# A change to a kernel

A Trainium2 kernel in Tile. Each change is traced through the code before it is run; then its result is given, and at the end why.

## The inputs

From the reference program:

~~~python
kernel_name = 'mk_adj_preln_d1_adj_64_e09971'
def setup_inputs(seed: int = 0):
    np.random.seed(seed)
    _w = jnp.asarray
    def _rec_inputs():
        import jax
        import jax.numpy as jnp
        _gk = jax.random.key(seed)
        x = -0.001547 + 1.001 * jax.random.normal(jax.random.fold_in(_gk, 1), (16, 1024, 64), jnp.float32)
        _a = jax.random.bernoulli(jax.random.fold_in(_gk, 2), 0.00390625, (16, 1024, 1024))
        _a = jnp.logical_or(_a, jnp.swapaxes(_a, -1, -2))
        _a = jnp.logical_or(_a, jnp.eye(1024, dtype=bool))
        _af = _a.astype(jnp.float32)
        adj = _af
        _nm = jnp.ones((16, 1024), dtype=bool)
        nodemask = _nm
        return x, adj, nodemask
    x, adj, nodemask = _rec_inputs()
    def _L0_gnn_setup():
        import jax, jax.numpy as jnp
        import numpy as np
        B, N, C, H = (8, 512, 64, 128)
        T, K = (10, 2)
        TAUS = (0.25, 0.5, 0.75)
        WTS = (0.25, 0.5, 0.25)
        EPS_GIN = 0.0
        AVG_DEG = 32.0
        key = jax.random.key(seed)
        ks = jax.random.split(key, 6)
        x = jax.random.normal(ks[0], (B, N, C), jnp.float32)
        u = jax.random.uniform(ks[1], (B, N, N))
        a = u < AVG_DEG / N
        adj = jnp.maximum(a, jnp.swapaxes(a, 1, 2)).astype(jnp.float32)
        mask = jax.random.bernoulli(ks[2], 0.9, (B, N))
        W1 = jax.random.normal(ks[3], (C, H), jnp.float32) / np.float32(np.sqrt(C))
        b1 = jnp.zeros((H,), jnp.float32)
        W2 = jax.random.normal(ks[4], (H, C), jnp.float32) / np.float32(np.sqrt(H))
        b2 = jnp.zeros((C,), jnp.float32)
        return {'x': x, 'adj': adj, 'mask': mask, 'W1': W1, 'b1': b1, 'W2': W2, 'b2': b2}
    _L0_gnn_all = _L0_gnn_setup()
    _L0_gnn_in = {k: v for k, v in _L0_gnn_all.items() if k in ('W1', 'b1', 'W2', 'b2', )}
    del _L0_gnn_all
    return {
        "x": x,
        "adj": adj,
        "nodemask": nodemask,
        "L0_gnn_W1": _L0_gnn_in["W1"],
        "L0_gnn_b1": _L0_gnn_in["b1"],
        "L0_gnn_W2": _L0_gnn_in["W2"],
        "L0_gnn_b2": _L0_gnn_in["b2"],
    }
~~~

## The kernel

This version passes the check below. Parts that the changes do not touch are left out, as marked.

~~~python
from contextlib import ExitStack
from itertools import chain
import concourse.bass as bass
import concourse.tile as tile
from concourse import mybir
from concourse._compat import with_exitstack
F32 = mybir.dt.float32
F16 = mybir.dt.float16
BF16 = mybir.dt.bfloat16
FP8 = mybir.dt.float8e4
FP8W = mybir.dt.float8e5
I32 = mybir.dt.int32
# ... lines 13 to 15 left out
OP = mybir.AluOpType
AX = mybir.AxisListType
P = 128
N = 1024
C = 64
H = 128
NT = N // P
HALF = 512
# ... lines 24 to 26 left out
NB = 32
NSEL = 6
FIELDS = ((0, 11), (11, 11), (22, 10))
CAP = 24
# ... lines 31 to 47 stand in the diff
    tc: tile.TileContext,
    x: bass.AP,
    adj: bass.AP,
    nodemask: bass.AP,
# ... lines 52 to 55 left out
    cbf: bass.AP,
    cf32: bass.AP,
    ci32: bass.AP,
    out: bass.AP,
):
    nc = tc.nc
    B = x.shape[0]
    assert B % 2 == 0 and x.shape[1:] == (N, C)
    cst = ctx.enter_context(tc.tile_pool(name="cst", bufs=1))
    wk = ctx.enter_context(tc.tile_pool(name="wk", bufs=2))
    psum = ctx.enter_context(tc.tile_pool(name="psum", bufs=1, space=bass.MemoryType.PSUM))
    dram = ctx.enter_context(tc.tile_pool(name="dram", bufs=2, space=bass.MemoryType.DRAM))
    kb = cst.tile([P, BF_AT], BF16, name="kb")
    nc.sync.dma_start(out=kb, in_=cbf[:, :BF_AT])
    kf = cst.tile([P, F32_AT], F32, name="kf")
# ... lines 71 to 73 left out
    (ident16, diff, same, fld0, fld1, fld2, prefix, magic, ones) = (
        kb[:, n * P:(n + 1) * P] for n in range(9)
    )
    fields = (fld0, fld1, fld2)
    iq = kb[:, 9 * P:10 * P]
    ident32 = kf[:, 0:P]
    pick = kf[:, P:P + 124]
    shift = ki[:, 0:1]
    one_i = ki[:, 1:2]
    iota_i = wk.tile([P, N], I32, name="iota_i", tag="skey", bufs=2)
    nc.gpsimd.iota(iota_i, pattern=[[1, N]], base=0, channel_multiplier=0)
    iota = cst.tile([P, N], F16, name="iota")
    nc.vector.tensor_copy(iota, iota_i)
    w1 = cst.tile([C, H], F32, name="w1")
    nc.sync.dma_start(out=w1, in_=W1)
    w2 = cst.tile([H, C], F32, name="w2")
    nc.sync.dma_start(out=w2, in_=W2)
    b1c = cst.tile([H, 1], F32, name="b1c")
    nc.sync.dma_start(out=b1c, in_=b1[:, None])
    b2r = cst.tile([1, C], F32, name="b2r")
    nc.sync.dma_start(out=b2r, in_=b2[None, :])
    ones_r = cst.tile([1, P], F32, name="ones_r")
# ... lines 96 to 108 left out
    def prep_pair(pr):
        xt = wk.tile([P, NT, 2, C], F32, name="xt")
# ... lines 111 to 114 left out
        rows = xt.rearrange("p t b c -> p (t b) c")
# ... lines 116 to 126 left out
        nc.scalar.activation(var, var, AF.Sqrt, bias=eps, scale=1.0 / C)
# ... lines 128 to 134 left out
        for half in range(2):
            tp = psum.tile([P, 4, P], F32, name="tp", tag="pk", bufs=2)
# ... lines 137 to 156 left out
        key, idx = ht, iota
        for s, pairs in exchanges():
# ... lines 159 to 179 left out
        rest = key
# ... lines 181 to 189 left out
        key = wk.tile([P, N], F32, name="kp", tag="skey", bufs=2)
        nc.vector.scalar_tensor_tensor(key, idx, float(N), iota, OP.mult, OP.add)
        yield
        for s, pairs in exchanges():
# ... lines 194 to 204 left out
        for half in range(2):
            tp = psum.tile([P, 4, P], F32, name="tp", tag="pk", bufs=2)
# ... lines 207 to 220 left out
            at = wk.tile([P, N], F32, name="at")
            nc.sync.dma_start(out=at, in_=at_batch(adj, b).rearrange("o n m -> (o n) m")[t * P:(t + 1) * P, :])
            ne = wk.tile([P, N], BF16, name="ne")
# ... lines 224 to 229 left out
            rk = wk.tile([P, N], F16, name="rk")
# ... lines 231 to 238 left out
            first = wk.tile([P, 1], F32, name="first")
# ... lines 240 to 264 left out
        for n, (lo, bits) in enumerate(FIELDS):
# ... lines 266 to 278 left out
    def main(b, background):
# ... lines 280 to 290 left out
        coef = wk.tile([P, 2, NSEL, HALF], BF16, name="coef", bufs=1)
        for half in range(2):
# ... lines 293 to 296 left out
            last = wk.tile([P, HALF], F32, name="last", bufs=1)
# ... lines 298 to 302 left out
                lo = wk.tile([P, HALF], I32, name="lo", tag="qi", bufs=2)
# ... lines 304 to 309 left out
        agg = []
        for half in range(2):
# ... lines 312 to 367 left out
            at = psum.tile([P, HALF], F32, name="place")
# ... lines 369 to 387 left out
        st = {}
# ... lines 389 to 409 left out
        res = wk.tile([P, NT, C], F32, name="res")
        for half in range(2):
            o = wk.tile([C, HALF], F32, name="o", bufs=1)
            nc.scalar.copy(o, agg[half])
            hp = psum.tile([P, HALF], F32, name="hp", tag="pk", bufs=2)
            nc.tensor.matmul(hp, w1, o, start=True, stop=True)
            h1 = wk.tile([P, HALF], F32, name="h1", bufs=1)
            nc.scalar.activation(h1, hp, AF.Relu, bias=b1c)
            yp = psum.tile([P, 4, C], F32, name="yp", tag="pk", bufs=2)
# ... lines 419 to 426 left out
    def drain(gen):
        for _ in gen:
            pass
    with tc.For_i(0, B, 2) as first:
        first_b.append(first)
        drain(prep_pair(0))
        for b in range(2):
            drain(prep_batch(b))
            main(b, iter(()))
@with_exitstack
def list_layer(
# ... lines 438 to 446 left out
    cbf: bass.AP,
    cf32: bass.AP,
    out: bass.AP,
    flag: bass.AP,
):
    nc = tc.nc
    B = x.shape[0]
    assert x.shape[1:] == (N, C)
    cst = ctx.enter_context(tc.tile_pool(name="cst", bufs=1))
# ... lines 456 to 471 stand in the diff
    nc.gpsimd.iota(iota_i, pattern=[[1, N]], base=0, channel_multiplier=0)
    iota = cst.tile([P, N], F16, name="iota")
    nc.vector.tensor_copy(iota, iota_i)
    w1 = cst.tile([P, H], F32, name="w1")
    for n in range(2):
        nc.sync.dma_start(out=w1[n * C:(n + 1) * C], in_=W1)
    w2 = cst.tile([H, C], F32, name="w2")
    nc.sync.dma_start(out=w2, in_=W2)
    b1c = cst.tile([H, 1], F32, name="b1c")
    nc.sync.dma_start(out=b1c, in_=b1[:, None])
    b2r = cst.tile([1, C], F32, name="b2r")
    nc.sync.dma_start(out=b2r, in_=b2[None, :])
    ones_r = cst.tile([1, P], F32, name="ones_r")
    nc.vector.memset(ones_r, 1.0)
    eps = cst.tile([P, 1], F32, name="eps")
    nc.vector.memset(eps, EPS)
    quarter = cst.tile([P, 1], F32, name="quarter")
    nc.vector.memset(quarter, 0.25)
    mask = cst.tile([P, B, NT], F32, name="mask")
# ... lines 491 to 503 stand in the diff
        for t in range(NT):
            at = wk.tile([P, N], F32, name="at", bufs=2)
            nc.sync.dma_start(out=at, in_=adj[b, t * P:(t + 1) * P, :])
# ... lines 507 to 513 stand in the diff
                        tp[:, s], sg[:, m * P:(m + 1) * P], ident16, start=(s == 0), stop=(s == 3 and t // 4 != n),
                        skip_group_check=True,
                    )
                if t // 4 == n:
                    nc.tensor.matmul(tp[:, t % 4], minus16, ident16, start=False, stop=True, skip_group_check=True)
                nc.scalar.activation(
# ... lines 520 to 531 stand in the diff
        nc.vector.tensor_scalar(many, nb, 10.0, None, OP.is_gt)
        nc.vector.tensor_scalar(sk, sk, 1, None, OP.logical_shift_right)
        nc.vector.tensor_tensor(many, many, mask[:, b], OP.mult)
        bias = wk.tile([P, NT], F32, name="bias")
        nc.vector.tensor_scalar(bias, sk, -1.5, -2047.0, OP.mult, OP.add)
        half = wk.tile([P, NT], F32, name="half")
        nc.vector.tensor_scalar(half, sk, 0.5, 1.0, OP.mult, OP.add)
        nc.vector.tensor_tensor(half, half, many, OP.mult)
        nc.vector.tensor_scalar(half, half, 1.0, None, OP.subtract)
        nbs[b] = bias, half
        yield 1.4
# ... lines 543 to 569 stand in the diff
    def keep(b):
        ne, rem = neT.pop(b), rems.pop(b)
        for t in range(NT):
# ... lines 573 to 579 stand in the diff
                    at = (4 * n + s) * P
                    nc.tensor.matmul(kp[:, s], rem[:, t, at:at + P], minus, start=False, stop=(s == 3))
                nc.scalar.activation(kept[:, 4 * n:4 * n + 4], kp, AF.Relu, saturate=False)
            code = psum.tile([P, NT, 33], F32, name="code", tag="code", bufs=2)
            for s in range(NT):
                nc.tensor.matmul(
                    code[:, s], kept[:, s], nibble, start=(s == 0), stop=(s == NT - 1), skip_group_check=True
                )
            nc.scalar.copy(pack[:, t, :KEYS], code.rearrange("p s k -> p (s k)"))
            yield 0.1
    def order(b):
        num = wk.tile([P, NT], F32, name="num")
        nc.vector.tensor_reduce(num, pack[:, :, :KEYS].rearrange("p t (s k) -> p t s k", k=33)[:, :, :, 32], AX.X, OP.add)
        nc.vector.tensor_scalar(over[:, 0, b], num, float(CAP - 1), None, OP.subtract)
        nc.vector.tensor_scalar(num, num, float(CAP - 1), None, OP.min)
        shape = [P, NT, CAP]
# ... lines 596 to 601 left out
        ps = psum.tile([P, NT + 1, CAP], F32, name="ps", tag="misc")
        for t in range(NT):
            nc.tensor.matmul(
                ps, ones16, more[:, t:t + 1].to_broadcast([P, NT + 1, CAP]), start=(t == 0), stop=False
            )
        for t in range(NT - 1):
            nc.tensor.matmul(
                ps[:, t + 1:NT], ones16, same[:, t:t + 1].to_broadcast([P, NT - 1 - t, CAP]),
                start=False, stop=False,
            )
        nc.tensor.matmul(ps[:, :NT], before16, same, start=False, stop=True)
        at = wk.tile(shape, F32, name="at_e", bufs=1)
# ... lines 614 to 620 stand in the diff
        numP = wk.tile([P, NT], F32, name="numP")
# ... lines 622 to 627 stand in the diff
            nc.vector.tensor_scalar(perm[:, t], iota, place_f[:, t:t + 1], None, OP.is_equal)
            yield 0.45
        perms[b] = perm, numP
# ... lines 631 to 644 stand in the diff
            for at in range(lo, hi, 8):
                nc.vector.max(keys[:, at:at + 8], left)
                if at + 8 < hi:
                    nc.vector.match_replace(rest, keys[:, at:at + 8], left, 0.0)
                    left = rest
            yield 0.45 * (hi - lo) / 4 - 0.45
        kI = wk.tile([P, PASSED[-1]], I32, name="kI")
        nc.vector.tensor_copy(kI, keys)
        at = wk.tile([P, PASSED[-1]], I32, name="at_i")
        nc.vector.tensor_scalar(at, kI, 255, None, OP.bitwise_and)
        nc.vector.tensor_scalar(at, at, -4, 1021, OP.mult, OP.add)
        cand = wk.tile([P, 4, PASSED[-1]], F32, name="cand", bufs=1)
        for e in range(4):
            bit = wk.tile([P, PASSED[-1]], I32, name="bit")
            nc.vector.tensor_scalar(bit, kI, 11 - e, 1, OP.logical_shift_right, OP.bitwise_and)
            nc.vector.scalar_tensor_tensor(cand[:, e], at, float(e), bit, OP.add, OP.mult)
        yield 3.0
        for k in range(NT):
            lo, hi = PASSED[k], PASSED[k + 1]
            left = cand[:, :, lo:hi]
            for at in range(lo, hi, 8):
                nc.vector.max(found[:, at:at + 8], left)
# ... lines 667 to 683 stand in the diff
        yield 1.5
    def weights(coef, num, n, top):
        at4 = wk.tile([P, n, 4], F32, name=f"at4_{n}")
        nc.vector.tensor_tensor(
            at4, num[:, :, None].to_broadcast([P, n, 4]), tau4[:, None, :].to_broadcast([P, n, 4]), OP.mult
        )
        hat = wk.tile([P, n, top, 4], F32, name=f"hat_{n}", bufs=1)
        nc.vector.tensor_tensor(
            hat, at4[:, :, None, :].to_broadcast([P, n, top, 4]),
            place[:, None, :top, None].to_broadcast([P, n, top, 4]), OP.subtract,
        )
        nc.scalar.activation(hat, hat, AF.Abs)
        nc.scalar.activation(hat, hat, AF.Relu, bias=quarter, scale=-0.25)
        nc.vector.tensor_reduce(coef, hat, AX.X, OP.add)
# ... lines 698 to 709 stand in the diff
        nc.scalar.activation(sq, h, AF.Square)
        var = wk.tile([P, NT], F32, name="var")
        nc.vector.tensor_reduce(var, sq, AX.X, OP.add)
        nc.scalar.activation(var, var, AF.Sqrt, bias=eps, scale=1.0 / C)
        nc.vector.reciprocal(var, var)
# ... lines 715 to 720 stand in the diff
        tables[b] = dram.tile([1 + N, C], F32, name="htab", bufs=4)
        for tab in (tables[b], group_tab[grp][at]):
# ... lines 723 to 746 stand in the diff
    def let_go(held):
        if held < 0.8:
# ... lines 749 to 864 stand in the diff
            done += cost / total
            while side is not None and spent / side_total < done:
                got = next(side, None)
                if got is None:
                    side = None
                else:
                    spent += got
        for _ in side or ():
            pass
    def both(*gens):
        gens = list(gens)
        while gens:
            for g in list(gens):
                got = next(g, None)
                if got is None:
# ... lines 880 to 887 stand in the diff
    def drain(*gens):
# ... lines 889 to 919 stand in the diff
    nc.tensor.matmul(fp, worst, ones_col(cst, nc), start=True, stop=True)
    nc.vector.tensor_scalar(flag, fp, 0.0, None, OP.is_gt)
def ones_col(pool, nc):
# ... lines 923 to 930 stand in the diff
    while p < size:
        k = p
        while k >= 1:
            for j in range(k % p, size - k, 2 * k):
                for i in range(min(k, size - j - k)):
                    if (i + j) // (2 * p) == (i + j + k) // (2 * p) and i + j + k < n:
                        pairs.append((i + j, i + j + k))
            k //= 2
        p *= 2
    return pairs
# ... lines 941 to 946 left out
def network(n, outs):
    text = SHORT.get(n)
    pairs = [(int(a, 16), int(b, 16)) for a, b in zip(text[::2], text[1::2])] if text else batcher(n)
    live, used = set(outs), []
    for a, b in reversed(pairs):
        if a in live or b in live:
# ... lines 953 to 959 stand in the diff
    tc: tile.TileContext,
    x: bass.AP,
    adj: bass.AP,
# ... lines 963 to 967 left out
    cbf: bass.AP,
    cf32: bass.AP,
    ci32: bass.AP,
    out: bass.AP,
):
# ... lines 973 to 975 left out
    full = tc.nc.values_load(flag[0:1, 0:1], min_val=0, max_val=1)
    with tc.If(full > 0):
        dense_layer(tc, x, adj, nodemask, W1, b1, W2, b2, cbf, cf32, ci32, out)
def constants():
# ... lines 980 to 984 left out
    mats = [
# ... lines 986 to 990 left out
        block * float(1 << 23),
        np.ones((P, P)),
        np.broadcast_to(mm, (P, P)),
    ]
    cbf = np.concatenate([np.asarray(a, np.float32) for a in mats], 1).astype(ml_dtypes.bfloat16)
    pick = np.arange(124)[None, :] - 60 == np.arange(P)[:, None] // NB
    cf32 = np.concatenate([np.eye(P), pick], 1).astype(np.float32)
    pos = np.arange(P) % NB
    inside = sum(np.where((pos >= lo) & (pos < lo + bits), pos - lo, 0) for lo, bits in FIELDS)
    ci32 = np.stack([30 - inside, np.ones(P)], 1).astype(np.int32)
    upper = 1.0 * (k < m) + 2048.0 * (k == m)
    nibble = sum(2.0 ** (11 - e) * (np.arange(P)[:, None] == 4 * np.arange(32)[None, :] + e) for e in range(4))
# ... lines 1003 to 1021 stand in the diff
    import numpy as np
    import concourse.bacc as bacc
    from concourse.bass_utils import run_bass_kernel_spmd
    cbf, cf32, ci32 = constants()
    given = {
        "x": x, "adj": adj, "nodemask": np.asarray(nodemask).view(np.uint8),
        "w1": L0_gnn_W1, "b1": L0_gnn_b1, "w2": L0_gnn_W2, "b2": L0_gnn_b2,
        "cbf": cbf, "cf32": cf32, "ci32": ci32,
# ... lines 1030 to 1032 left out
    for name, a in given.items():
        a = np.ascontiguousarray(a)
        arrays[f"in_{name}_dram"] = a
        args.append(nc.dram_tensor(f"in_{name}_dram", a.shape, mybir.dt.from_np(a.dtype), kind="ExternalInput").ap())
    args.append(nc.dram_tensor("out_dram", tuple(x.shape), F32, kind="ExternalOutput").ap())
# ... lines 1038 to 1041 left out
~~~

## The check

Each version is built for the chip and then run in the instruction-level simulator with its race detector on. The run must end, and the outputs must be finite and agree with the reference within bounds. A version can fail by a data race, a semaphore race, a deadlock, NaN or inf, wrong values, a read of memory that it has not written, or a refusal by the build. The simulator fills memory that was never written with NaN and refuses most reads of bytes that still belong to an earlier tile. Tile gives a tile its slot at its first write; tiles of one tag take their slots in the order in which the code first writes them, while other ready work may be reordered; a deadlock over slots is found when the kernel is built.

## Change 1, to the kernel above

~~~diff
--- before.py
+++ after.py
@@ -31,17 +31,24 @@
 TOP = 19
 CAPS = (13, 11, 11, 10, 9, 8, 7, 6)
 CLASSES = (((0,), 13), ((1, 2, 3), 11), ((4, 5), 9), ((6, 7), 7))
+LEAST = (8, 4, 4, 4, 4, 4, 0, 0)
 MANY = 10
 FEW = 32
 GROUP = 8
 KEYS = NT * 33
 PASSED = (0, 24, 40, 56, 72, 80, 88, 96, 104)
 BIG = 3.0e38
+FIRST = CAPS[0] - 1
+OWN = KEYS
+VALUES = OWN + 3
+PACKED = VALUES + 3 * C
 BF_AT = 10 * P
-BF_COLS = 11 * P + 33
+FP8_PARTS = (0, P, 2 * P, 3 * P, 4 * P, 4 * P + 33, 4 * P + 48)
+BF_PARTS = (0, P, 2 * P, 3 * P, 4 * P, 4 * P + PACKED, 4 * P + PACKED + NT, 4 * P + PACKED + 3 * NT)
 F32_AT = P + 124
-F32_PARTS = (0, P, P + 4, P + 4 + TOP, P + 28 + TOP, P + 36 + TOP, P + 44 + TOP, P + 44 + TOP + GROUP // 4)
-F32_COLS = F32_PARTS[-1]
+F32_PARTS = [0]
+for width in (P, 4, TOP, CAP, NT, NT, NT, GROUP // 4, GROUP // 4):
+    F32_PARTS.append(F32_PARTS[-1] + width)
 @with_exitstack
 def dense_layer(
     ctx: ExitStack,
@@ -456,16 +463,19 @@
     wk = ctx.enter_context(tc.tile_pool(name="wk", bufs=2))
     psum = ctx.enter_context(tc.tile_pool(name="psum", bufs=1, space=bass.MemoryType.PSUM))
     dram = ctx.enter_context(tc.tile_pool(name="dram", bufs=2, space=bass.MemoryType.DRAM))
-    kb = cst.tile([P, BF_COLS], BF16, name="kb")
-    nc.sync.dma_start(out=kb, in_=cbf[:, BF_AT:BF_AT + BF_COLS])
-    ident16, ones16, base = kb[:, 0:P], kb[:, P:2 * P], kb[0:1, 2 * P:2 * P + KEYS + 1]
-    minus16, before16 = kb[:, 5 * P:6 * P], kb[:, 6 * P:7 * P]
-    kw = cst.tile([P, 4 * P + 33], FP8W, name="kw")
-    nc.vector.tensor_copy(kw, kb[:, 7 * P:11 * P + 33], saturate=False)
-    plus, minus, upper, full, nibble = (*(kw[:, n * P:(n + 1) * P] for n in range(4)), kw[:, 4 * P:])
-    kf = cst.tile([P, F32_COLS], F32, name="kf")
-    nc.sync.dma_start(out=kf, in_=cf32[:, F32_AT:F32_AT + F32_COLS])
-    ident32, tau4, place, desc, cap, row, shift = (
+    raw = wk.tile([P, FP8_PARTS[-1]], BF16, name="raw", tag="sg")
+    nc.sync.dma_start(out=raw, in_=cbf[:, BF_AT:BF_AT + FP8_PARTS[-1]])
+    kw = cst.tile([P, FP8_PARTS[-1]], FP8W, name="kw")
+    nc.vector.tensor_copy(kw, raw, saturate=False)
+    plus, minus, upper, full, nibble, one = (kw[:, lo:hi] for lo, hi in zip(FP8_PARTS, FP8_PARTS[1:]))
+    kb = cst.tile([P, BF_PARTS[-1]], BF16, name="kb")
+    nc.sync.dma_start(out=kb, in_=cbf[:, BF_AT + FP8_PARTS[-1]:])
+    ident16, ones16, minus16, before16, base, blocks, own2 = (
+        kb[:, lo:hi] for lo, hi in zip(BF_PARTS, BF_PARTS[1:])
+    )
+    kf = cst.tile([P, F32_PARTS[-1]], F32, name="kf")
+    nc.sync.dma_start(out=kf, in_=cf32[:, F32_AT:F32_AT + F32_PARTS[-1]])
+    ident32, tau4, place, desc, cap, least, row, shift, out_row = (
         kf[:, lo:hi] for lo, hi in zip(F32_PARTS, F32_PARTS[1:])
     )
     iota_i = wk.tile([P, N], I32, name="iota_i", tag="at", bufs=2)
@@ -491,13 +501,14 @@
     mu = wk.tile([P, B, NT], U8, name="mu", bufs=1)
     nc.sync.dma_start(out=mu, in_=nodemask.rearrange("b (t p) -> p b t", p=P))
     nc.vector.tensor_copy(mask, mu)
-    over = cst.tile([P, 2, B, NT], F32, name="over")
-    place_of = cst.tile([P, B, NT], I32, name="place_of")
+    over = cst.tile([P, 3, B, NT], F32, name="over")
+    mask2 = cst.tile([P, B, NT], F32, name="mask2")
+    node = cst.tile([P, B, NT], F32, name="node")
     neT, nbs, rems, perms = {}, {}, {}, {}
-    pack = cst.tile([P, NT, KEYS + 1], F16, name="pack")
-    nc.vector.tensor_scalar(pack[:, :, KEYS], row, 1.0, None, OP.add)
-    lists, coefs, tables, ys = {}, {}, {}, {}
-    group_idx, group_num, group_tab = {}, {}, {}
+    pack = cst.tile([P, NT, PACKED], BF16, name="pack")
+    nc.vector.tensor_copy(pack[:, :, OWN:OWN + 2], own2.rearrange("p (t k) -> p t k", k=2))
+    lists, owns, coefs, tables = {}, {}, {}, {}
+    group_idx, group_own, group_num, group_mask, group_tab, counts = {}, {}, {}, {}, {}, {}
     def load(b):
         ne = wk.tile([P, NT, N], FP8, name="ne", bufs=2)
         neT[b] = ne
@@ -507,7 +518,7 @@
             sg = wk.tile([P, N], BF16, name="sg")
             nc.scalar.activation(sg, at, AF.Sign)
             for n in range(2):
-                tp = psum.tile([P, 4, P], F32, name="tp", tag="mx", bufs=4)
+                tp = psum.tile([P, 4, P], F32, name="tp", tag="mx", bufs=3)
                 for s in range(4):
                     m = 4 * n + s
                     nc.tensor.matmul(
@@ -520,12 +531,17 @@
                     ne[:, 4 * n:4 * n + 4, t * P:(t + 1) * P], tp, AF.Relu, saturate=False
                 )
             yield 0.1
+        cnt = wk.tile([NT, N], BF16, name="cnt", bufs=1)
+        counts[b] = cnt
+        for n in range(2):
+            cols = slice(n * HALF, (n + 1) * HALF)
+            cp = psum.tile([NT, HALF], F32, name="cp", tag="mx", bufs=3)
+            for s in range(NT):
+                nc.tensor.matmul(cp, one[:, 7 - s:15 - s], ne[:, s, cols], start=(s == 0), stop=(s == NT - 1))
+            nc.scalar.copy(cnt[:, cols], cp)
         nb = psum.tile([P, NT], F32, name="nb", tag="misc")
         for t in range(NT):
-            for s in range(NT):
-                nc.tensor.matmul(
-                    nb[:, t:t + 1], ne[:, s, t * P:(t + 1) * P], full[:, 0:1], start=(s == 0), stop=(s == NT - 1)
-                )
+            nc.tensor.matmul(nb[:, t:t + 1], cnt[:, t * P:(t + 1) * P], ones16[0:NT, 0:1], start=True, stop=True)
         sk = wk.tile([P, NT], I32, name="sk")
         nc.vector.tensor_scalar(sk, nb, 1.0, None, OP.add)
         many = wk.tile([P, NT], F32, name="many")
@@ -543,27 +559,23 @@
     def drop(b):
         ne = neT[b]
         bias, half = nbs.pop(b)
+        cnt = counts.pop(b)
         rem = wk.tile([P, NT, N], BF16, name="rem", tag="wide", bufs=1)
         rems[b] = rem
         for t in range(NT):
             ts = slice(t * P, (t + 1) * P)
             dist = wk.tile([P, N], F16, name="dist")
             for n in range(2):
-                rk = psum.tile([P, HALF], F32, name="rk", tag="mx", bufs=4)
-                last = 4 * n + 3
-                for s in range(last + 1):
-                    lo = max(s - 4 * n, 0)
-                    if s >= 4 * n:
-                        nc.tensor.matmul(
-                            rk[:, lo * P:(lo + 1) * P], ne[:, s, ts], upper,
-                            start=(s == 0), stop=(s == last), skip_group_check=True,
-                        )
-                        lo += 1
-                    if lo < 4:
-                        nc.tensor.matmul(
-                            rk[:, lo * P:], ne[:, s, ts], full[:, None, :].to_broadcast([P, 4 - lo, P]),
-                            start=(s == 0 and n == 1), stop=False, skip_group_check=True,
-                        )
+                rk = psum.tile([P, HALF], F32, name="rk", tag="mx", bufs=3)
+                nc.tensor.matmul(
+                    rk, cnt[:, ts], blocks[0:NT, 4 * n:4 * n + 4, None].to_broadcast([NT, 4, P]), start=True, stop=False,
+                    skip_group_check=True,
+                )
+                for s in range(4):
+                    nc.tensor.matmul(
+                        rk[:, s * P:(s + 1) * P], ne[:, 4 * n + s, ts], upper, start=False, stop=(s == 3),
+                        skip_group_check=True,
+                    )
                 nc.scalar.activation(dist[:, n * HALF:(n + 1) * HALF], rk, AF.Abs, bias=bias[:, t:t + 1])
             nc.vector.tensor_scalar(rem[:, t], dist, half[:, t:t + 1], None, OP.is_equal)
             yield 0.5
@@ -573,7 +585,7 @@
             ts = slice(t * P, (t + 1) * P)
             kept = wk.tile([P, NT, P], FP8, name="kept")
             for n in range(2):
-                kp = psum.tile([P, 4, P], F32, name="kp", tag="mx", bufs=4)
+                kp = psum.tile([P, 4, P], F32, name="kp", tag="mx", bufs=3)
                 nc.tensor.matmul(kp, plus, ne[:, 4 * n:4 * n + 4, ts], start=True, stop=False)
                 nc.tensor.matmul(kp, minus, rem[:, 4 * n:4 * n + 4, ts], start=False, stop=False)
                 for s in range(4):
@@ -614,7 +626,7 @@
         nc.vector.tensor_tensor(at, ps[:, :NT], same, OP.mult)
         place_f = wk.tile([P, NT], F32, name="place_f")
         nc.vector.tensor_reduce(place_f, at, AX.X, OP.add)
-        nc.vector.tensor_scalar(place_of[:, b], place_f, float(N - 1), 0.0, OP.min, OP.max)
+        nc.vector.scalar_tensor_tensor(mask2[:, b], place_f, float(FEW), mask[:, b], OP.is_ge, OP.mult)
         nc.vector.tensor_tensor(
             at, ps[:, NT:].to_broadcast(shape), row[:, :, None].to_broadcast(shape), OP.is_le
         )
@@ -622,6 +634,7 @@
         nc.vector.tensor_reduce(numP, at[:, :, 1:], AX.X, OP.add)
         nc.vector.tensor_scalar(numP, numP, -1.0, float(CAP - 1), OP.mult, OP.add)
         nc.vector.tensor_tensor(over[:, 1, b], numP, cap, OP.subtract)
+        nc.vector.tensor_tensor(over[:, 2, b], least, numP, OP.subtract)
         yield 2.2
         perm = wk.tile([P, NT, N], BF16, name="perm", tag="wide", bufs=1)
         for t in range(NT):
@@ -631,14 +644,15 @@
     def collect(b):
         perm, numP = perms.pop(b)
         keys = wk.tile([P, PASSED[-1]], F32, name="keys")
-        found = wk.tile([P, PASSED[-1] + NT], F32, name="found")
+        found = wk.tile([P, PASSED[-1] + 1], F32, name="found")
+        st = wk.tile([P, NT, PACKED - OWN], BF16, name="st", bufs=1)
         for k in range(NT):
-            flat = psum.tile([P, KEYS + 1], F32, name="codeP", tag="code", bufs=2)
+            flat = psum.tile([P, PACKED], F32, name="codeP", tag="code", bufs=2)
             code = flat[:, :KEYS].rearrange("p (s k) -> p s k", k=33)
-            nc.tensor.matmul(flat, ones16[0:1], base, start=True, stop=False)
+            nc.tensor.matmul(flat, ones16[0:1], base[0:1], start=True, stop=False)
             for t in range(NT):
                 nc.tensor.matmul(flat, perm[:, t, k * P:(k + 1) * P], pack[:, t], start=False, stop=(t == NT - 1))
-            nc.scalar.copy(found[:, PASSED[-1] + k:PASSED[-1] + k + 1], flat[:, KEYS:])
+            nc.scalar.copy(st[:, k], flat[:, OWN:])
             left = code[:, :, :32]
             rest = wk.tile([P, NT, 32], F32, name="rest", bufs=1)
             lo, hi = PASSED[k], PASSED[k + 1]
@@ -667,17 +681,29 @@
                 if at + 8 < hi:
                     nc.vector.match_replace(left, found[:, at:at + 8], left, 0.0)
             yield 0.25 * (hi - lo) / 4 - 0.25
-        idx = wk.tile([P, PASSED[-1] + NT], I32, name="idx", bufs=4)
+        idx = wk.tile([P, PASSED[-1] + 1], I32, name="idx", bufs=4)
+        nc.vector.tensor_tensor(node[:, b], st[:, :, 0], st[:, :, 1], OP.add)
+        nc.vector.tensor_copy(found[:, PASSED[-1]:], node[:, b, 0:1])
         nc.vector.tensor_scalar(idx, found, float(N), 0.0, OP.min, OP.max)
+        nc.vector.tensor_scalar(node[:, b], node[:, b], 1.0, None, OP.subtract)
         lists[b] = idx
+        if b % 2 == 0:
+            owns[b // 2] = wk.tile([P, NT, 2, C], F32, name="own", bufs=3)
+        own = owns[b // 2][:, :, b % 2]
+        hi, mid, lo = (st[:, :, VALUES - OWN + C * n:VALUES - OWN + C * n + C] for n in range(3))
+        nc.vector.tensor_tensor(own, hi, mid, OP.add)
+        nc.vector.tensor_tensor(own, own, lo, OP.add)
         grp, at = divmod(b, GROUP)
         if at == 0:
-            group_idx[grp] = wk.tile([P, GROUP // 4, CAP], I32, name="gidx", bufs=1)
+            group_idx[grp] = wk.tile([P, GROUP // 4, CAP - 1 - FIRST], I32, name="gidx", bufs=1)
+            group_own[grp] = wk.tile([P, GROUP // 4], I32, name="gown", bufs=1)
             group_num[grp] = wk.tile([P, GROUP // 4], F32, name="gnum", bufs=1)
-        rows = slice(FEW * (at % 4), FEW * (at % 4) + FEW)
-        nc.sync.dma_start(out=group_idx[grp][rows, at // 4, :CAP - 1], in_=idx[0:FEW, 0:CAP - 1])
-        nc.sync.dma_start(out=group_idx[grp][rows, at // 4, CAP - 1:], in_=idx[0:FEW, PASSED[-1]:PASSED[-1] + 1])
-        nc.sync.dma_start(out=group_num[grp][rows, at // 4:at // 4 + 1], in_=numP[0:FEW, 0:1])
+            group_mask[grp] = wk.tile([P, GROUP // 4], BF16, name="gmask", bufs=1)
+        rows, q = slice(FEW * (at % 4), FEW * (at % 4) + FEW), slice(at // 4, at // 4 + 1)
+        nc.sync.dma_start(out=group_idx[grp][rows, at // 4], in_=idx[0:FEW, FIRST:CAP - 1])
+        nc.sync.dma_start(out=group_own[grp][rows, q], in_=idx[0:FEW, PASSED[-1]:])
+        nc.sync.dma_start(out=group_num[grp][rows, q], in_=numP[0:FEW, 0:1])
+        nc.sync.dma_start(out=group_mask[grp][rows, q], in_=st[0:FEW, 0, 2:3])
         if b % 2 == 0:
             coefs[b // 2] = wk.tile([P, 2, NT, MANY], F32, name="coef", bufs=3)
         weights(coefs[b // 2][:, b % 2], numP, NT, MANY)
@@ -698,12 +724,12 @@
     none = cst.tile([1, C], F32, name="none")
     nc.vector.memset(none, BIG)
     def normalize(b):
-        xt = wk.tile([P, NT, C], F32, name="xt", tag="xr", bufs=2)
+        xt = wk.tile([P, NT, C], F32, name="xt", bufs=1)
         nc.sync.dma_start(out=xt, in_=x[b].rearrange("(t p) c -> p t c", p=P))
         mean = wk.tile([P, NT], F32, name="mean")
         nc.vector.tensor_reduce(mean, xt, AX.X, OP.add)
         nc.vector.tensor_scalar(mean, mean, 1.0 / C, None, OP.mult)
-        h = wk.tile([P, NT, C], F32, name="h", bufs=2)
+        h = wk.tile([P, NT, C], F32, name="h", bufs=1)
         nc.vector.tensor_tensor(h, xt, mean[:, :, None].to_broadcast([P, NT, C]), OP.subtract)
         yield 1.6
         sq = wk.tile([P, NT, C], F32, name="sq", tag="res", bufs=1)
@@ -715,6 +741,9 @@
         yield 0.9
         nc.vector.tensor_tensor(h, h, var[:, :, None].to_broadcast([P, NT, C]), OP.mult)
         nc.vector.tensor_scalar(h, h, 0.0, None, OP.max)
+        hi, mid, lo = (pack[:, :, VALUES + C * n:VALUES + C * n + C] for n in range(3))
+        nc.scalar.copy(hi, h)
+        nc.scalar.copy(pack[:, :, OWN + 2], mask[:, b])
         grp, at = divmod(b, GROUP)
         if at == 0:
             group_tab[grp] = dram.tile([GROUP, 1 + N, C], F32, name="gtab", bufs=2)
@@ -723,24 +752,26 @@
             nc.sync.dma_start(out=tab[0:1], in_=none)
             nc.sync.dma_start(out=tab[1:].rearrange("(t p) c -> p t c", p=P), in_=h)
         yield 1.2
-    gathered = {}
-    def y_rows(b):
-        if b not in ys:
-            ys[b] = dram.tile([N, C], F32, name="yd", bufs=B)
-        return ys[b]
-    def fetch(m, halves=(0, 1)):
-        for tiles, slots in CLASSES:
+        rest = wk.tile([P, NT, C], F32, name="hrest", tag="res", bufs=1)
+        nc.vector.tensor_tensor(rest, h, hi, OP.subtract)
+        nc.scalar.copy(mid, rest)
+        nc.vector.tensor_tensor(lo, rest, mid, OP.subtract)
+        yield 1.5
+    pairs = B // 2
+    gathered, groups = {}, {}
+    def fetch(m, classes=CLASSES, halves=(0, 1)):
+        for tiles, slots in classes:
             n = len(tiles)
             if (m, tiles) not in gathered:
-                gathered[m, tiles] = wk.tile([P, slots + 1, 2, n, C], F32, name=f"g{tiles[0]}")
+                gathered[m, tiles] = wk.tile([P, slots, n, 2, C], F32, name=f"g{tiles[0]}", bufs=2 - tiles[0] // 4)
             g = gathered[m, tiles]
-            for k in tiles:
-                for h in halves:
-                    idx, tab = lists[2 * m + h], tables[2 * m + h]
-                    for s in (*range(CAPS[k] - 1), slots - 1):
-                        at = PASSED[-1] + k if s == slots - 1 else PASSED[k] + s
+            for h in halves:
+                idx, tab = lists[2 * m + h], tables[2 * m + h]
+                for k in tiles:
+                    for s in range(CAPS[k] - 1):
+                        at = PASSED[k] + s
                         nc.gpsimd.indirect_dma_start(
-                            out=g[:, s, h, k - tiles[0]], out_offset=None, in_=tab,
+                            out=g[:, s, k - tiles[0], h], out_offset=None, in_=tab,
                             in_offset=bass.IndirectOffsetOnAxis(ap=idx[:, at:at + 1], axis=0),
                         )
     pause = cst.tile([P, 1], F32, name="pause")
@@ -749,116 +780,166 @@
             return held
         nc.vector.memset(pause, 0.0)
         return 0.0
-    def sort(g, slots, top, coef, acc):
-        nc.tensor.matmul(acc, ident32, g[:, slots - 1], start=True, stop=False)
-        shape = [P] + list(g.shape[2:])
-        where, spare = list(range(slots)), slots
-        cost = 0.15 + shape[-1] * shape[-2] * (shape[-3] if len(shape) > 3 else 1) / 960
-        held = 0.0
-        for lo, hi, low, high in NETWORKS[slots]:
-            pa, pb = where[lo], where[hi]
+    def sort(lines, spare, first, top, coef, acc):
+        nc.tensor.matmul(acc, ident32, lines[-1], start=True, stop=False, skip_group_check=True)
+        lines, slots = list(lines), len(lines)
+        shape = list(spare.shape)
+        size = 1
+        for d in shape[1:]:
+            size *= d
+        cost, held = 0.15 + size / 960, 0.0
+        for lo, hi, low, high in NETWORKS[slots, first, top]:
+            pa, pb = lines[lo], lines[hi]
             if low and high:
-                nc.vector.tensor_tensor(g[:, spare], g[:, pa], g[:, pb], OP.min)
-                nc.vector.tensor_tensor(g[:, pb], g[:, pa], g[:, pb], OP.max)
-                where[lo], spare = spare, pa
+                nc.vector.tensor_tensor(spare, pa, pb, OP.min)
+                nc.vector.tensor_tensor(pb, pa, pb, OP.max)
+                lines[lo], spare = spare, pa
                 yield 2 * cost
             else:
-                to = pa if low else pb
-                nc.vector.tensor_tensor(g[:, to], g[:, pa], g[:, pb], OP.min if low else OP.max)
+                nc.vector.tensor_tensor(pa if low else pb, pa, pb, OP.min if low else OP.max)
                 yield cost
             held = let_go(held + cost * (low + high))
-        for s in range(top):
-            v = g[:, where[s]]
+        for s in range(first, top):
+            v = lines[s]
             nc.vector.tensor_tensor(v, v, coef(s).to_broadcast(shape), OP.mult)
-            nc.tensor.matmul(acc, ident32, v, start=False, stop=(s == top - 1))
+            nc.tensor.matmul(acc, ident32, v, start=False, stop=(s == top - 1), skip_group_check=True)
             held = let_go(held + cost)
             yield cost
+    def terms(acc, out):
+        for n in range(3):
+            to = out[n]
+            nc.scalar.copy(to, acc)
+            if n < 2:
+                nc.tensor.matmul(acc, minus16, to, start=False, stop=True, skip_group_check=True)
     def aggregate(m):
         coef = coefs.pop(m)
-        o = wk.tile([P, 2, NT, C], F32, name="o", bufs=1)
-        for tiles, slots in CLASSES:
-            lo, n = tiles[0], len(tiles)
-            g = gathered.pop((m, tiles))
-            for k in tiles:
-                if CAPS[k] < slots:
-                    nc.vector.memset(g[:, CAPS[k] - 1:slots - 1, :, k - lo], BIG)
-            acc = psum.tile([P, 2, n, C], F32, name="acc", tag="agg")
-            yield from sort(g, slots, wanted(slots), lambda s: coef[:, :, lo:lo + n, s:s + 1], acc)
-            nc.scalar.copy(o[:, :, lo:lo + n], acc)
+        own = owns.pop(m)
+        grp, at = divmod(2 * m, GROUP)
+        if at == 0:
+            groups[grp] = wk.tile([P, CAP + 1, GROUP // 4, C], F32, name="gg", bufs=1)
+        gg, g0 = groups[grp], gathered[m, CLASSES[0][0]]
         for h in range(2):
-            b = 2 * m + h
-            y = wk.tile([P, NT, C], F32, name="y", bufs=1)
-            yield from mlp(o[:, h], NT, y)
-            yd = y_rows(b)
-            nc.sync.dma_start(out=yd[FEW:P], in_=y[FEW:P, 0])
-            nc.sync.dma_start(out=yd[P:].rearrange("(t p) c -> p t c", p=P), in_=y[:, 1:])
-    def mlp(o, n, y):
-        half = n // 2
-        tp = psum.tile([P, half, P], F32, name="ot", tag="misc")
-        for m in range(half):
-            nc.tensor.transpose(tp[:, m], o[:, 2 * m:2 * m + 2].rearrange("p t c -> p (t c)"), ident32)
-        ot = wk.tile([P, half, P], F32, name=f"ot{n}", bufs=1)
-        nc.scalar.copy(ot, tp)
-        yield 0.0
-        hs = []
-        for p in range(2):
-            hp = psum.tile([P, half, P], F32, name="hp", tag="misc")
-            nc.tensor.matmul(hp, w1[p * C:(p + 1) * C], ot[p * C:(p + 1) * C], start=True, stop=True)
-            h1 = wk.tile([P, half, P], F32, name=f"h1{n}")
+            rows, q = slice(FEW * ((at + h) % 4), FEW * ((at + h) % 4) + FEW), (at + h) // 4
+            nc.sync.dma_start(out=gg[rows, :FIRST, q], in_=g0[0:FEW, :FIRST, 0, h])
+            nc.sync.dma_start(out=gg[rows, CAP - 1, q], in_=own[0:FEW, 0, h])
+        if at + 2 == GROUP:
+            fetch_group(grp)
+        o = wk.tile([P, NT, 2, 3 * C], BF16, name="o", bufs=1)
+        for half in (1, 0):
+            acc = psum.tile([P, 4, 2, C], F32, name="acc", tag="agg", bufs=2)
+            for tiles, slots in CLASSES[2 * half:2 * half + 2][::-1]:
+                lo, n = tiles[0], len(tiles)
+                g = gathered.pop((m, tiles))
+                for k in tiles:
+                    if CAPS[k] < slots:
+                        nc.vector.memset(g[:, CAPS[k] - 1:slots - 1, k - lo], BIG)
+                lines = [*(g[:, s] for s in range(slots - 1)), own[:, lo:lo + n]]
+                yield from sort(
+                    lines, g[:, slots - 1], *window(tiles, slots),
+                    lambda s: coef[:, :, lo:lo + n, s:s + 1].rearrange("p h n s -> p n h s"),
+                    acc[:, lo - 4 * half:lo - 4 * half + n],
+                )
+            if half and m + 1 < pairs:
+                fetch(m + 1, CLASSES[2:])
+            terms(acc, [o[:, 4 * half:4 * half + 4, :, C * n:C * n + C] for n in range(3)])
+        for h in range(2):
+            yield from mlp(2 * m + h, o[:, :, h])
+    def mlp(b, o):
+        res = wk.tile([P, NT, C], F32, name="y")
+        nc.sync.dma_start(out=res, in_=x[b].rearrange("(t p) c -> p t c", p=P))
+        for n in range(2):
+            at = wk.tile([P, NT, HALF], BF16, name="at_p", bufs=1)
+            for t in range(NT):
+                nc.vector.tensor_scalar(
+                    at[:, t], iota[:, n * HALF:(n + 1) * HALF], node[:, b, t:t + 1], None, OP.is_equal
+                )
+                if t % 2:
+                    yield 0.6
+            high = psum.tile([P, HALF], F32, name="high", tag="agg", bufs=2)
+            for t in range(NT):
+                nc.tensor.matmul(high, o[:, t, 0:2 * C], at[:, t], start=(t == 0), stop=(t == NT - 1))
+            low = psum.tile([C, HALF], F32, name="low", tag="agg", bufs=2)
+            for t in range(NT):
+                nc.tensor.matmul(low, o[:, t, 2 * C:], at[:, t], start=(t == 0), stop=(t == NT - 1))
+            highs = wk.tile([P, HALF], F32, name="highs", bufs=1)
+            nc.scalar.copy(highs, high)
+            lows = wk.tile([C, HALF], F32, name="lows", bufs=1)
+            nc.scalar.copy(lows, low)
+            yield 1.0
+            hp = psum.tile([P, HALF], F32, name="hp", tag="misc")
+            nc.tensor.matmul(hp, w1, highs, start=True, stop=False)
+            nc.tensor.matmul(hp, w1[0:C], lows, start=False, stop=True)
+            h1 = wk.tile([P, HALF], F32, name="h1", bufs=1)
             nc.scalar.activation(h1, hp, AF.Relu, bias=b1c)
-            hs.append(h1)
-            yield 0.0
+            yield 1.0
+            rows = slice(4 * n, 4 * n + 4)
+            output(h1, 4, mask2[:, b, rows], res[:, rows])
+            yield 1.0
+        nc.sync.dma_start(out=out[b].rearrange("(t p) c -> p t c", p=P), in_=res)
+    def output(h1, n, mask, x):
         yp = psum.tile([P, n, C], F32, name="yp", tag="misc")
-        nc.tensor.matmul(yp, ones_r, b2r[:, None, :].to_broadcast([1, n, C]), start=True, stop=False)
-        for p in range(2):
-            for m in range(half):
-                nc.tensor.matmul(yp[:, 2 * m + p], hs[p][:, m], w2, start=False, stop=(p == 1 and m == half - 1))
-        nc.scalar.copy(y, yp)
-        yield 0.0
+        nc.tensor.matmul(
+            yp, ones_r, b2r[:, None, :].to_broadcast([1, n, C]), start=True, stop=False, skip_group_check=True
+        )
+        for k in range(n):
+            nc.tensor.matmul(
+                yp[:, k], h1[:, k * P:(k + 1) * P], w2, start=False, stop=(k == n - 1), skip_group_check=True
+            )
+        nc.vector.tensor_tensor(yp, yp, mask[:, :, None].to_broadcast([P, n, C]), OP.mult)
+        nc.vector.tensor_tensor(x, x, yp, OP.add)
+    flat_x, flat_out = x.rearrange("b n c -> (b n) c"), out.rearrange("b n c -> (b n) c")
     def fetch_group(grp):
         n = GROUP // 4
         raw, tab = group_idx.pop(grp), group_tab.pop(grp).rearrange("b n c -> (b n) c")
-        off = wk.tile([P, n, CAP], I32, name="goff", bufs=1)
-        nc.vector.tensor_tensor(off, raw, shift[:, :, None].to_broadcast([P, n, CAP]), OP.add)
-        idx = wk.tile([P, n, CAP], I32, name="gat", bufs=1)
+        off = wk.tile(list(raw.shape), I32, name="goff", bufs=1)
+        nc.vector.tensor_tensor(off, raw, shift[:, :, None].to_broadcast(list(raw.shape)), OP.add)
+        idx = wk.tile(list(raw.shape), I32, name="gat", bufs=1)
         nc.vector.tensor_scalar(idx, off, float(GROUP * (1 + N) - 1), 0.0, OP.min, OP.max)
-        g = wk.tile([P, CAP + 1, n, C], F32, name="gg", bufs=1)
-        gathered["group", grp] = g
+        to = wk.tile([P, n], I32, name="gto", bufs=1)
+        nc.vector.tensor_tensor(to, group_own.pop(grp), out_row, OP.add)
+        nc.vector.tensor_scalar(to, to, float(GROUP * N * grp), None, OP.add)
+        xg = wk.tile([P, n, C], F32, name="gx", bufs=1)
         for k in range(n):
-            for s in range(CAP):
+            for s in range(CAP - 1 - FIRST):
                 nc.gpsimd.indirect_dma_start(
-                    out=g[:, s, k], out_offset=None, in_=tab,
+                    out=groups[grp][:, FIRST + s, k], out_offset=None, in_=tab,
                     in_offset=bass.IndirectOffsetOnAxis(ap=idx[:, k, s:s + 1], axis=0),
                 )
+            nc.gpsimd.indirect_dma_start(
+                out=xg[:, k], out_offset=None, in_=flat_x,
+                in_offset=bass.IndirectOffsetOnAxis(ap=to[:, k:k + 1], axis=0),
+            )
+        gathered["group", grp] = to, xg
     def aggregate_group(grp):
         n = GROUP // 4
-        g = gathered.pop(("group", grp))
+        gg = groups.pop(grp)
+        to, xg = gathered.pop(("group", grp))
         coef = wk.tile([P, n, TOP], F32, name="gcoef", bufs=1)
         weights(coef, group_num.pop(grp), n, TOP)
         yield 1.0
-        acc = psum.tile([P, n, C], F32, name="gacc", tag="agg")
-        yield from sort(g, CAP, TOP, lambda s: coef[:, :, s:s + 1], acc)
-        o = wk.tile([P, n, C], F32, name="go", bufs=1)
-        nc.scalar.copy(o, acc)
-        y = wk.tile([P, n, C], F32, name="gy", bufs=1)
-        yield from mlp(o, n, y)
-        for b in range(GROUP):
-            nc.sync.dma_start(out=y_rows(GROUP * grp + b)[0:FEW], in_=y[FEW * (b % 4):FEW * (b % 4 + 1), b // 4])
-    def finish(b):
-        yn = wk.tile([P, NT, C], F32, name="yn", bufs=2)
-        for t in range(NT):
+        acc = psum.tile([P, n, C], F32, name="gacc", tag="agg", bufs=2)
+        lines = [gg[:, s] for s in range(CAP)]
+        yield from sort(lines, gg[:, CAP], *window((0,), CAP), lambda s: coef[:, :, s:s + 1], acc)
+        o = wk.tile([P, n * C], F32, name="go", bufs=1)
+        nc.scalar.copy(o, acc.rearrange("p k c -> p (k c)"))
+        yield 0.0
+        tp = psum.tile([P, P], F32, name="ot", tag="misc")
+        nc.tensor.transpose(tp, o, ident32)
+        ot = wk.tile([P, P], F32, name="got", bufs=1)
+        nc.scalar.copy(ot, tp)
+        yield 0.0
+        h1 = wk.tile([P, n, P], F32, name="gh1", bufs=1)
+        for k in range(n):
+            hp = psum.tile([P, P], F32, name="hp", tag="misc")
+            nc.tensor.matmul(hp, w1[k * C:(k + 1) * C], ot[k * C:(k + 1) * C], start=True, stop=True)
+            nc.scalar.activation(h1[:, k], hp, AF.Relu, bias=b1c)
+            yield 0.0
+        output(h1.rearrange("p k r -> p (k r)"), n, group_mask.pop(grp), xg)
+        for k in range(n):
             nc.gpsimd.indirect_dma_start(
-                out=yn[:, t], out_offset=None, in_=ys[b],
-                in_offset=bass.IndirectOffsetOnAxis(ap=place_of[:, b, t:t + 1], axis=0),
+                out=flat_out, out_offset=bass.IndirectOffsetOnAxis(ap=to[:, k:k + 1], axis=0),
+                in_=xg[:, k], in_offset=None,
             )
-        yield 0.0
-        xr = wk.tile([P, NT, C], F32, name="xr", bufs=2)
-        nc.sync.dma_start(out=xr, in_=x[b].rearrange("(t p) c -> p t c", p=P))
-        res = wk.tile([P, NT, C], F32, name="res", bufs=1)
-        nc.vector.tensor_tensor(res, yn, mask[:, b, :, None].to_broadcast([P, NT, C]), OP.mult)
-        nc.vector.tensor_tensor(res, res, xr, OP.add)
-        nc.sync.dma_start(out=out[b].rearrange("(t p) c -> p t c", p=P), in_=res)
-        yield 1.4
     def weave(main, total, side, side_total):
         done = spent = 0.0
         for cost in main:
@@ -880,8 +961,9 @@
                     gens.remove(g)
                 else:
                     yield got
-    def prepare(b):
-        yield from both(drop(b), load(b + 1) if b + 1 < B else iter(()), normalize(b))
+    def prepare(b, ahead=True):
+        following = load(b + 1) if ahead and b + 1 < B else iter(())
+        yield from both(drop(b), following, normalize(b))
         yield from keep(b)
         yield from order(b)
         yield from collect(b)
@@ -889,31 +971,18 @@
         for g in gens:
             for _ in g:
                 pass
-    drain(load(0), prepare(0))
-    fetch(0, (0,))
-    drain(prepare(1))
-    pairs, per = B // 2, GROUP // 2
-    ready, waiting = [], []
+    drain(load(0), prepare(0, False))
+    fetch(0, halves=(0,))
+    drain(load(1), prepare(1))
+    fetch(0, halves=(1,))
     for m in range(pairs + 1):
-        begun = [finish(b) for b in ready[:2]]
-        ready = ready[2:]
-        for g in begun:
-            next(g)
-        work = []
-        if m < pairs:
-            if m % per == per - 1:
-                fetch_group(m // per)
-                work.append(aggregate_group(m // per))
-            fetch(m, (0, 1) if m else (1,))
-        if m:
-            work.append(aggregate(m - 1))
-            waiting += [2 * m - 2, 2 * m - 1]
+        if 0 < m < pairs:
+            fetch(m, CLASSES[:2])
+        work = [aggregate(m - 1)] if m else []
+        if m and 2 * m % GROUP == 0:
+            work.append(aggregate_group(2 * m // GROUP - 1))
         side = chain(*(prepare(b) for b in (2 * m + 2, 2 * m + 3) if b < B))
-        weave(chain(*work, *begun, (1.0,)), 115.0 if m else 1.0, side, 85.0)
-        grouped = GROUP * ((m + 1) // per)
-        ready += [b for b in waiting if b < grouped]
-        waiting = [b for b in waiting if b >= grouped]
-    drain(*(finish(b) for b in ready))
+        weave(chain(*work, (1.0,)), 140.0 if m else 1.0, side, 85.0)
     worst = wk.tile([P, 1], F32, name="worst")
     nc.vector.tensor_reduce(worst, over.rearrange("p a b t -> p (a b t)"), AX.X, OP.max)
     fp = psum.tile([1, 1], F32, name="fp", tag="misc")
@@ -923,8 +992,8 @@
     t = pool.tile([P, 1], F32, name="ones_c")
     nc.vector.memset(t, 1.0)
     return t
-def wanted(n):
-    return -(-3 * (n - 1) // 4) + 1
+def window(tiles, n):
+    return min(LEAST[k] for k in tiles) // 4, -(-3 * (n - 1) // 4) + 1
 def batcher(n):
     size = 1 << (n - 1).bit_length()
     pairs, p = [], 1
@@ -953,7 +1022,9 @@
             used.append((a, b, a in live, b in live))
             live |= {a, b}
     return used[::-1]
-NETWORKS = {n: network(n, range(wanted(n))) for n in (CAP, *(slots for _, slots in CLASSES))}
+NETWORKS = {
+    (n, *window(tiles, n)): network(n, range(*window(tiles, n))) for tiles, n in (*CLASSES, ((0,), CAP))
+}
 @with_exitstack
 def quantile_graph_layer(
     ctx: ExitStack,
@@ -1003,19 +1074,23 @@
     nibble = np.concatenate([nibble, np.ones((P, 1))], 1)
     base = 255 - np.arange(2 * P).reshape(NT, 32)
     base = np.concatenate([base, np.zeros((NT, 1))], 1).reshape(1, -1)
-    base = np.concatenate([base, np.zeros((1, 3 * P - KEYS))], 1)
+    base = np.concatenate([base, np.zeros((1, PACKED - KEYS))], 1)
     eye, ones = np.eye(P), np.ones((P, P))
-    lists = np.concatenate(
-        [eye, ones, np.broadcast_to(base, (P, 3 * P)), -eye, 1.0 * (k < m), eye, -eye, upper, ones, nibble], 1
-    )
-    cbf = np.concatenate([cbf, lists.astype(ml_dtypes.bfloat16)], 1)
     p, t = np.arange(P)[:, None], np.arange(NT)[None, :]
+    one = np.broadcast_to(np.arange(15) == 7, (P, 15))
+    blocks = 1.0 * (p < t)
+    own = np.stack([np.broadcast_to(p + 1, (P, NT)), np.broadcast_to(P * t, (P, NT))], 2).reshape(P, 2 * NT)
+    fp8 = [eye, -eye, upper, ones, nibble, one]
+    bf = [eye, ones, -eye, 1.0 * (k < m), np.broadcast_to(base, (P, PACKED)), blocks, own]
+    cbf = np.concatenate([cbf, *(a.astype(ml_dtypes.bfloat16) for a in fp8 + bf)], 1)
     cap = np.where((p < FEW) & (t == 0), CAP, np.asarray(CAPS)[None, :]) - 1
     tau4 = np.broadcast_to([0.25, 0.5, 0.5, 0.75], (P, 4))
     place = np.broadcast_to(np.arange(TOP), (P, TOP))
     desc = np.broadcast_to(CAP - 1 - np.arange(CAP), (P, CAP))
     shift = (4 * np.arange(GROUP // 4)[None, :] + p // FEW) * (1 + N)
-    parts = [np.eye(P), tau4, place, desc, cap, P * t + p, shift]
+    out_row = (4 * np.arange(GROUP // 4)[None, :] + p // FEW) * N - 1
+    least = np.broadcast_to(LEAST, (P, NT))
+    parts = [np.eye(P), tau4, place, desc, cap, least, P * t + p, shift, out_row]
     cf32 = np.concatenate([cf32, *parts], 1).astype(np.float32)
     return cbf, cf32, ci32
 def kernel(x, adj, nodemask, L0_gnn_W1, L0_gnn_b1, L0_gnn_W2, L0_gnn_b2):
~~~

### Trace

1. Diff, in order.
- Constants: FP8_PARTS, BF_PARTS, F32_PARTS, LEAST, FIRST=12, OWN=264, VALUES=267, PACKED=459.
- Loads: `raw` (tag sg), `kw`, `kb`, `kf`. `over` grows to 3 planes; `mask2` and `node` are new; `pack` becomes BF16, 459 wide.
- load/drop: block counts `cnt` (bufs=1); tag mx goes from 4 to 3.
- order: `mask2`, third `over` plane.
- collect: `st` (bufs=1), `own` (bufs=3), and `gidx`, `gown`, `gnum`, `gmask`, each bufs=1.
- normalize: a three-way split of h goes into `pack`.
- fetch/sort/aggregate: `g*` layout, `gg`, `acc` shared by two classes, `terms`.
- mlp/output: one-hot products in tags agg (2) and misc (1).
- Group: `fetch_group` moves into `aggregate`; `aggregate_group` scatters to `out`.
- Main loop: new order of fetches and groups. Host constants follow.

2. Do the constants line up? FP8_PARTS gives widths 128, 128, 128, 128, 33, 15; the host's list is eye, -eye, upper, ones, nibble, one. BF_PARTS gives 128 four times, 459, 8, 16, matching eye, ones, -eye, k<m, base, blocks, own. F32_PARTS has nine widths and nine names, in the order of `parts`. These agree.

3. PSUM banks: mx 3, code 2, misc 1, agg 2 make 8. `codeP` is 459 fp32, 1836 bytes, inside one bank. `acc` is 4*2*64=512 fp32, one whole bank. It fits.

4. Block counts: `one[:, 7 - s:15 - s]` puts its 1 in column s, so row s of `cp` counts block s. Counts are at most 128, exact in BF16. `blocks`, p<t, then adds the earlier blocks; `upper` adds the block itself with start=False on bits already set by the full-width start. Correct.

5. Is `cnt` (bufs=1) overwritten under `drop(b)`? In `both`, drop goes first in every round. Its eight trips are traced in rounds 0 to 7, and load first writes the new `cnt` in round 8. The new tile only waits for all of drop(b)'s reads. That closes the hazard, but records a dependence: cnt(b+1) needs drop(b) to be complete.

6. `pack` in BF16: codes are multiples of 256 up to 3840, four significant bits; base reaches 255; own2 holds p+1≤128 and 128t. All exact.

7. Accumulation bits in `aggregate`, half=1. `CLASSES[2:4][::-1]` sorts (6,7) first, into acc[:, 2:4], then (4,5), into acc[:, 0:2]. Each `sort` opens with `nc.tensor.matmul(acc, ident32, lines[-1], start=True, ...)`. The PSUM page of the Trainium skill states that a start clears the bits of the whole 2 KiB bank in the quadrants written. So (4,5)'s start leaves columns 2:4 with their data but with bits clear. Then `terms` issues `nc.tensor.matmul(acc, minus16, to, start=False, ...)` over all of acc. On columns 2:4 that overwrites with -hi instead of forming acc-hi. The second term becomes -hi and the third 0, so the three sum to zero. Half 0 does the same to tiles 1, 2, 3. This would be wrong values, if the program gets to run.

8. Group buffers: when is each old tile last read, against the next group's first write? B=16, GROUP=8. collect(8) has at=0 and makes group 1's tiles. It is traced in the side work with 2m+2=8, so m=3. `if m and 2 * m % GROUP == 0` starts aggregate_group(0) at m=4. In the earlier code it started at m=3, `m % per == per - 1`, and was first in `work`.
- gidx, gown: old reads are in fetch_group(0), inside aggregate(3) at m=4. Their inputs come from collects 0 to 7 only and the tags goff, gat, gto are fresh, so they may run early. No cycle from these.
- gnum: read by `weights` in aggregate_group(0), with its own tags at4_2, hat_2, gcoef. It may run early too.
- gmask: read by `output(h1..., group_mask.pop(grp), xg)`, near the end of aggregate_group(0), after the sort, gacc, transpose and hp.

9. Follow gmask. collect(8)'s `nc.sync.dma_start(out=group_mask[grp][rows, q], in_=st[0:FEW, 0, 2:3])` is the first write of the second gmask tile. With bufs=1 it waits for aggregate_group(0)'s `output`. Until then it remains a pending reader of st(8), and `st` also has bufs=1. collect(9)'s first `nc.scalar.copy(st[:, k], flat[:, OWN:])` therefore waits. `code` has two slots, so flats k=0 and k=1 stay held and k=2 cannot be written. Hence collect(9) never finishes reading perm(9) and `pack`.

10. What does that hold up before aggregate_group(0)? At m=4 the side work is prepare(10) and prepare(11). drop(10) writes `rem`, tag wide, bufs=1, which waits for perm(9). `dist` has two slots and mx three, so drop(10) stalls after a few tiles and cnt(10) is never fully read. By step 5 load(11)'s `cnt` cannot be written, so its `nb`, tag misc, bufs=1, cannot either. order(10)'s `ps`, also misc, waits as well, since keep(10) writes `pack` only after collect(9) has read it.

11. Does `nb`(11) come before aggregate_group(0)'s misc tiles in code order? Weave pairs 140 of main against 85 of side. `nb`(11) is reached after about nine rounds of `both`, roughly 9 side units: 8*0.5 of drop, 0.8 of load, under 6 of normalize. That is near 15 main units, while aggregate(3) is still sorting. `ot`, `hp`, `yp` of aggregate_group(0) come at the end of main, and even mlp(6)'s `hp` comes after the sorts. Tiles of one tag are first written in code order, so `yp` waits for `nb`(11).

12. The ring: gmask(1) waits on output(0); output(0)'s `yp` on `nb`(11); `nb`(11) on cnt(11); cnt(11) on drop(10); drop(10) on perm(9)'s release; that on collect(9); collect(9) on st(9); st(9) on st(8)'s release; that on the gmask(1) write. Could reordering break it? Every link is a slot or a data dependence, with no engine-order link, so moving ready work does not help.

13. Other places: sort's spare is written before it is read; unused slots are memset to BIG; least/window agree (8//4=2, 4//4=1, 0). The space total cannot be formed, since many tiles are in left-out lines.

14. Two faults stand. The cleared bits would give finite wrong values, but only in a run. The slot ring through gmask and st holds on every schedule and is found when the kernel is built, so it should be met first. The forecast is a deadlock.

Verdict before the run: it deadlocks (chance of passing: 3 in 100).

### Result

The version deadlocked.

~~~text
DeadlockException: Deadlock detected!
Tile gmask_10223 (needed by I-10227, InstDMACopy from kernel.py::706) is waiting for a slot of tag 'gmask' (without tag= or offset=, a tile's tag is its name) of pool 'wk' (bufs=1); all of that tag's slots are held by gmask_869.
Tile gg_14630 (needed by I-14632, InstDMACopy from kernel.py::824) is waiting for a slot of tag 'gg' (without tag= or offset=, a tile's tag is its name) of pool 'wk' (bufs=1); all of that tag's slots are held by gg_4015.
Tile xt_14679 (needed by I-14680, InstDMACopy from kernel.py::728) is waiting for a slot of tag 'xt' (without tag= or offset=, a tile's tag is its name) of pool 'wk' (bufs=1); all of that tag's slots are held by xt_12896.
Tile codeP_11019 (needed by I-11020, InstMatmult from kernel.py::652) is waiting for a slot of tag 'code' of pool 'psum' (bufs=2); all of that tag's slots are held by codeP_10959, codeP_10994.
Tile h_12901 (needed by I-12902, InstTensorTensor from kernel.py::733) is waiting for a slot of tag 'h' (without tag= or offset=, a tile's tag is its name) of pool 'wk' (bufs=1); all of that tag's slots are held by h_11759.
Tile dist_11818 (needed by I-11825, InstActivation from kernel.py::579) is waiting for a slot of tag 'dist' (without tag= or offset=, a tile's tag is its name) of pool 'wk' (bufs=2); all of that tag's slots are held by dist_11717, dist_11770.
Tile rk_11877 (needed by I-11878, InstMatmult from kernel.py::570) is waiting for a slot of tag 'mx' of pool 'psum' (bufs=3); all of that tag's slots are held by rk_11819, rk_11826, rk_11870.
Tile sg_11981 (needed by I-11982, InstActivation from kernel.py::519) is waiting for a slot of tag 'sg' (without tag= or offset=, a tile's tag is its name) of pool 'wk' (bufs=2); all of that tag's slots are held by sg_11890, sg_11943.
Tile rem_11716 (needed by I-11732, InstTensorScalarPtr from kernel.py::580) is waiting for a slot of tag 'wide' of pool 'wk' (bufs=1); all of that tag's slots are held by perm_10920.
[cut]
~~~

## Trying a fix

Steps 8 to 12 found this: gmask_10223 is group 1's mask from collect(8), while gmask_869 awaits aggregate_group(0). The codeP, dist, rk and rem lines match its ring. Two masks must coexist. Step 7's bank clearing is mended too.

~~~diff
--- before.py
+++ after.py
@@ -699,5 +699,5 @@
             group_own[grp] = wk.tile([P, GROUP // 4], I32, name="gown", bufs=1)
             group_num[grp] = wk.tile([P, GROUP // 4], F32, name="gnum", bufs=1)
-            group_mask[grp] = wk.tile([P, GROUP // 4], BF16, name="gmask", bufs=1)
+            group_mask[grp] = wk.tile([P, GROUP // 4], BF16, name="gmask", bufs=2)
         rows, q = slice(FEW * (at % 4), FEW * (at % 4) + FEW), slice(at // 4, at // 4 + 1)
         nc.sync.dma_start(out=group_idx[grp][rows, at // 4], in_=idx[0:FEW, FIRST:CAP - 1])
@@ -781,6 +781,6 @@
         nc.vector.memset(pause, 0.0)
         return 0.0
-    def sort(lines, spare, first, top, coef, acc):
-        nc.tensor.matmul(acc, ident32, lines[-1], start=True, stop=False, skip_group_check=True)
+    def sort(lines, spare, first, top, coef, acc, start=True):
+        nc.tensor.matmul(acc, ident32, lines[-1], start=start, stop=False, skip_group_check=True)
         lines, slots = list(lines), len(lines)
         shape = list(spare.shape)
@@ -838,5 +838,5 @@
                     lines, g[:, slots - 1], *window(tiles, slots),
                     lambda s: coef[:, :, lo:lo + n, s:s + 1].rearrange("p h n s -> p n h s"),
-                    acc[:, lo - 4 * half:lo - 4 * half + n],
+                    acc[:, lo - 4 * half:lo - 4 * half + n], lo > 4 * half,
                 )
             if half and m + 1 < pairs:
~~~

With two gmask slots, collect(8) can write group 1's mask and release st before group 0's output. The other group reads can run early, and B=16 makes only two groups. In each acc bank only the class sorted first now starts; the second finds clear bits and overwrites its own columns, so terms subtracts properly. The extra slot is tiny, but the SBUF total is likely tight and left-out lines may hide another fault. Chance of passing: 77 in 100.

The patched version passed the check.

The pass confirms the ring's cure and a sound whole with both repairs. The bank repair was not run alone, and the patched version was not run on a chip. The patch cures both faults, for one small slot, and keeps the change and its overlap. "Two masks must coexist" is too strong: an early copy of group 0's mask into a fresh tile in `fetch_group` could also free the slot. The "likely tight" SBUF total was a guess resting partly on left-out lines.

## Why change 1 failed

The deciding rule is Tile's, and the check's text gives it: a tile gets its slot at its first write, and tiles of one tag are first written in code order. A bufs=1 tile therefore needs every read of the old tile to be able to finish without anything that waits for the new one. Before the change there was no `gmask`, and the group work of `m % per == per - 1` was placed first in its trip's main work.

The second fault rests on the rule for written-bits that step 7 takes from the PSUM page of the Trainium skill. Before the change each class had its own `acc` tile and no matmul added to it after `sort`, so a start could clear no bits that another class still needed. In the patched version only the class sorted first in a bank starts, and it clears the bits of the whole bank. The second class's opening matmul finds them clear, overwrites its own columns and sets them, so `terms` can subtract on all of `acc`.

On a chip. The build stops while the instructions are being ordered, so no program exists and nothing reaches a chip.

The trace in hindsight. The forecast of a deadlock was right, and step 9 decided it: codeP_11019 waiting behind two held `codeP` tiles matches its stop at k=2.

Step 11, "roughly 9 side units" and "near 15 main units": the yields are 8*0.5 + 8*0.1 + (1.6+0.9+1.2+1.5) = 10.0, or 10.0*140/85 = 16.5. The order still holds.

Step 12's ring is sound, but the message shows an earlier stop: `load(11)` already stands at `sg`, before `cnt`. Main work may likewise stop at `mlp(6)`'s `hp`, which shares the `misc` slot, before `yp`.

Step 7's second fault, cleared bits that make three terms sum to zero, was never seen in a run of its own.

To carry over. When a change delays the reader of a bufs=1 tile, check whether the next group's first write is traced earlier, and follow that write's source tile to the slots it holds. When classes come to share one accumulator bank, check that no start of one class falls between the opening matmul of another class in the same quadrants and a matmul that must still add to that other class's sum.
